# A change to a kernel

A Trainium2 kernel in raw Bass. Each change is traced through the code before it is run; then its result is given, and at the end why.

## The inputs

From the reference program:

~~~python
kernel_name = 'mk_adj_preln_d4_adj_r2_91ec05'
~~~

The reference program's inputs, by name, type and shape:

~~~text
x: float32 [4096, 128]
adj: float32 [4096, 4096]
L0_gnn_W: float32 [128, 128]
L0_gnn_b: float32 [128]
L1_gnn_weight: float32 [128, 128]
L1_gnn_bias: float32 [128]
L2_gnn_W: float32 [128, 128]
L2_gnn_b: float32 [128]
L3_gnn_weights: float32 [128, 128]
~~~

## The kernel

This version passes the check below. Parts that the changes do not touch are left out, as marked.

~~~python
import concourse.bass as bass
from concourse import mybir
from contextlib import ExitStack
FP32 = mybir.dt.float32
FP32R = mybir.dt.float32r
ALU = mybir.AluOpType
ACT = mybir.ActivationFunctionType
N = 4096
F = 128
P = 128
LAYERS = 4
SLAB = 512
SLABS = N // SLAB
TILES = SLAB // P
CHUNKS = N // SLAB
UNIT = 2 * SLAB
LAST = CHUNKS - 1
RING = 7
SPLIT = 4
RING_PER_SLAB = 2 * LAST
UNITS_PER_SLAB = 2 * CHUNKS
LN_EPS = 1e-5
TINY = 1e-15
TINY2 = TINY * TINY
MAXNORM = 1.0 - 1e-5
CLIP = 1.0 - 1e-7
ATANH_MAX = 6.1030338227611125
SERIES_BELOW = 0.25
SERIES = [1.0 / 11, 1.0 / 9, 1.0 / 7, 1.0 / 5, 1.0 / 3]
STEPS_AT = {0: ["stats"], 1: ["sum"], 2: ["turn_deg"], 3: ["deg1", "ln"], 5: ["rows"], 7: ["h", "scale", "own", "own"],
            8: ["turn_h"], 9: ["hT", "own_rows"], 10: ["times_w", "evac"], 11: ["s_next"]}
def first_pass(i):
# ... lines 33 to 35 left out
    steps, pos, own, turn = [], 0, 0, 0
    while pos <= 11 or below or late or above:
# ... lines 38 to 53 left out
        elif mine:
            steps.append(("below", mine.pop(0)))
        turn = 1 - turn
        pos += 1
    return steps
FIRST_PASS = [first_pass(i) for i in range(SLABS + 1)]
def ring_order():
    units = [u for steps in FIRST_PASS for name, u in steps if name in ("below", "above")]
    for i in range(SLABS - 3, -1, -1):
        units += [(i, c, h) for c in range(LAST - 1, i, -1) for h in range(2)]
    return units
def split_order():
    units = [u for steps in FIRST_PASS for name, u in steps if name in ("below", "own")]
    for i in range(SLABS - 2, -1, -1):
        units += [(i, c, h) for c in range(LAST, i, -1) for h in range(2)]
    return units
RING0 = ring_order()
SPLIT0 = split_order()
PASS1_RING = 2 * (6 * (SLABS - 1) + LAST)
PASS1_SPLIT = 2 * (SLABS * (SLABS - 1) // 2 + SLABS)
EVACS0 = 2 * SLABS - 1
ABOVE = [u for u in RING0[:PASS1_RING] if u[1] > u[0]]
AT = dict(turn_o=1, x=4, ln=6, h=8, turn_h=7, hT=10, times_w=9, s_next=12)
AT_HYP = dict(turn_o=1, relu=4, post1=5, post2=7, tanh=8, x=9, ln=11, h=12, turn_h=11, hT=14, times_w=13, s_next=15)
AT_HYP0 = dict(turn_o=1, relu=4, post1=4, post2=5, tanh=6, x=6, ln=7, h=8, turn_h=7, hT=9, times_w=9, s_next=11)
GROUPS = [(6, 2), (4, 2), (2, 2), (1, 1), (0, 1)]
PASS2 = len(SPLIT0) - PASS1_SPLIT
POST0 = dict(turn_o=0, x=3, ln=5, h=6, turn_h=5, hT=7, times_w=6, s_next=8)
POST0_LAST = dict(turn_o=1, x=4, ln=5, h=6, turn_h=5, hT=7, times_w=6, s_next=8)
HYP_PAIR = [9, 12, 14, 15, 17, 19]
HYP_ONE = [13, 15, 16, 17, 18, 19]
HYP_LAST = [8, 9, 10, 11, 12, 13]
def schedule():
    at = {}
    for n in range(SLABS):
        base, steps = (7 * n, POST0) if n < SLABS - 1 else (PASS2, POST0_LAST)
        for name, off in steps.items():
            at.setdefault(base + off, []).append((name, n))
    for q, (slab, width) in enumerate(GROUPS):
        n = LAST - slab
        base, offs = (7 * n, HYP_PAIR if width == 2 else HYP_ONE) if slab else (PASS2, HYP_LAST)
        for k, off in enumerate(offs):
            at.setdefault(base + off, []).append((f"hyp{k + 1}", q))
    return at
SCHEDULE = schedule()
def split_index(layer, slab, u):
    return layer * SLABS * UNITS_PER_SLAB + slab * UNITS_PER_SLAB + u
def ring_laps(layer, slab):
    return len(RING0) // RING + (layer - 1) * SLABS * RING_PER_SLAB // RING + slab * (RING_PER_SLAB // RING)
def evac_index(layer, slab):
    return EVACS0 + (layer - 1) * SLABS + slab
def slab0_chunks(layer):
    return list(range(LAST, -1, -1)) if layer == 1 else list(range(CHUNKS))
def place(layer, slab):
    return LAST - slab if layer == 1 else slab
def build(nc, adj, adj_rows, x_in, w_in, bias_in, out):
    ctx = ExitStack()
    with ctx:
        def sb(name, shape, dt=FP32):
            return ctx.enter_context(nc.sbuf_tensor(name, shape, dt))
        def pb(name, shape):
            return ctx.enter_context(nc.psum_tensor(name, shape, FP32))
        def sem(name):
            return ctx.enter_context(nc.semaphore(name))
        raw = sb("raw", [P, RING, UNIT])
        res = sb("res", [P, SLABS, 2 * UNIT])
        diag0 = sb("diag0", [P, 2 * UNIT])
        diag1 = sb("diag1", [P, 2 * UNIT])
        diag = [diag0, diag1]
        hi = sb("hi", [P, SPLIT, UNIT], FP32R)
        lo = sb("lo", [P, SPLIT, UNIT], FP32R)
        x = sb("x", [P, N // P, F])
        s_next = sb("s_next", [P, N // P, F])
        s_hi = sb("s_hi", [P, N // P, F], FP32R)
        s_lo = sb("s_lo", [P, N // P, F], FP32R)
        w = sb("w", [P, LAYERS, F])
        bias = sb("bias", [P, 3, F])
        hyp_b = sb("hyp_b", [P, 1, F])
        o_sb = sb("o_sb", [P, SLAB])
        h = sb("h", [P, TILES, F])
        hT = sb("hT", [P, SLAB])
        above = sb("above", [P, 2, TILES, CHUNKS])
        above_sum = sb("above_sum", [P, TILES])
# ... lines 137 to 142 left out
        deg1 = sb("deg1", [P, TILES])
        minus_half = sb("minus_half", [P, TILES])
        half = sb("half", [P, 2, 2 * TILES])
        stats = sb("stats", [P, TILES, 6])
        mv = sb("mv", [P, TILES, 2])
        var_eps = sb("var_eps", [P, TILES])
        rstd = sb("rstd", [P, TILES])
        ln_scale = sb("ln_scale", [P, TILES])
        ln_bias = sb("ln_bias", [P, TILES])
        spare = sb("spare", [P, 1])
        junk_a = diag1[:, 0:UNIT].rearrange("p (t f) -> p t f", f=F)
        junk_v = diag1[:, UNIT:2 * UNIT].rearrange("p (t f) -> p t f", f=F)
        sq = sb("sq", [P, 2, 2 * TILES])
        nrm = sb("nrm", [P, 2, 2 * TILES])
        hyp = sb("hyp", [P, 32, 2 * TILES])
        bstat = sb("bstat", [P, 16])
        acc = [pb(f"acc{b}", [P, SLAB]) for b in range(2)]
        row_ps = [pb(f"row_ps{b}", [P, SLAB]) for b in range(2)]
        deg_ps = pb("deg_ps", [P, TILES])
        o_ps = pb("o_ps", [P, TILES, P])
        h_ps = pb("h_ps", [P, SLAB])
        m_ps = pb("m_ps", [P, TILES, F])
        raw_landed = [sem(f"raw_landed{n}") for n in range(RING)]
        res_landed = sem("res_landed")
        diag_landed = sem("diag_landed")
# ... lines 168 to 175 left out
        s_hi_ready = sem("s_hi_ready")
# ... lines 177 to 188 left out
        post_tanh = sem("post_tanh")
        x_ready = sem("x_ready")
        stats_ready = sem("stats_ready")
        mv_ready = sem("mv_ready")
        var_ready = sem("var_ready")
        rstd_ready = sem("rstd_ready")
        scale_ready = sem("scale_ready")
        ln_ready = sem("ln_ready")
        h_ready = sem("h_ready")
        h_turned = sem("h_turned")
        hT_ready = sem("hT_ready")
        m_ready = sem("m_ready")
        hyp_sq = sem("hyp_sq")
        hyp_step = sem("hyp_step")
        hyp_to_pool = sem("hyp_to_pool")
        hyp_pow = sem("hyp_pow")
        hyp_to_act = sem("hyp_to_act")
        hyp_act = sem("hyp_act")
        m_copied = sem("m_copied")
        hyp_done = sem("hyp_done")
        bias_step = sem("bias_step")
        bias_pow = sem("bias_pow")
        bias_tanh = sem("bias_tanh")
        HYP_TO_ACT = 3 * len(GROUPS)
        HYP_TO_POOL = 2 * len(GROUPS)
        LINKS = {0: 1, 1: 6, 2: 1, 3: 0}
        def rows(t, slab, k=None):
            return t[:, bass.ds(slab * TILES, TILES), :] if k is None else t[:, bass.ds(slab * TILES + k, 1), :]
        def d_of(slab, k=None):
            return scale_d[:, bass.ds(slab * TILES, TILES)] if k is None else scale_d[:, bass.ds(slab * TILES + k, 1)]
        def source0(unit):
            i, c, hh = unit
            if c == LAST:
                return res[:, i, hh * UNIT:(hh + 1) * UNIT], res_landed, 16 * (i + 1)
            if c == i:
                return diag[i % 2][:, hh * UNIT:(hh + 1) * UNIT], diag_landed, 16 * (i + 1)
            n = RING0.index(unit) if c < i else len(RING0) - 1 - RING0[::-1].index(unit)
            return raw[:, n % RING, :], raw_landed[n % RING], 16 * (n // RING + 1)
        def source(layer, slab, u, chunks):
            c, hh = chunks[u // 2], u % 2
            if c == LAST:
                return res[:, bass.ds(slab, 1), hh * UNIT:(hh + 1) * UNIT], None, None
            r = u - (2 if LAST in chunks[:u // 2] else 0)
            return raw[:, r % RING:r % RING + 1, :], raw_landed[r % RING], (ring_laps(layer, slab) + r // RING + 1) * 16
        def slabs_of(eng, layer, body):
            body(layer, 0, slab0_chunks(layer))
            with eng.Fori(0, (SLABS - 2) // 2) as it:
                body(layer, it * 2 + 1, list(range(CHUNKS)), 1)
                body(layer, it * 2 + 2, list(range(CHUNKS)), 0)
            body(layer, SLABS - 1, list(range(CHUNKS)))
        def table(layer, slab):
            first = isinstance(slab, int) and slab == 0
            if layer == (2 if first else 1):
                return AT_HYP0 if first else AT_HYP
            return AT
        block = ctx.enter_context(nc.Block())
        @block.sync
        def _(sp):
            def load_unit(slot, row, user, used, landed, adj=adj):
                if user is not None:
                    sp.wait_ge(user, used)
                sp.dma_start(raw[:, slot, :], adj[bass.ds(row, P), :]).then_inc(landed, 16)
            def row_of(i, c, hh):
                return ((i * CHUNKS + c) * 2 + hh) * P
            def user_of(n):
                if n < PASS1_RING and RING0[n] in ABOVE:
                    return above_ready, ABOVE.index(RING0[n]) + 1
                return lo_ready, SPLIT0.index(RING0[n]) + 1
            def load0(n):
                user, used = user_of(n - RING) if n >= RING else (None, None)
                above = n < PASS1_RING and RING0[n] in ABOVE
                load_unit(n % RING, row_of(*RING0[n]), user, used, raw_landed[n % RING], adj_rows if above else adj)
# ... lines 261 to 279 left out
            def body(layer, slab, chunks, parity=None):
                skip = 2 if layer == 1 else 0
                first = isinstance(slab, int) and slab == 0
                for r, (c, hh) in enumerate((c, hh) for c in chunks if c != LAST for hh in range(2)):
                    if r >= RING:
                        u = r - RING + (skip if first else 0)
                        user, used = lo_ready, split_index(layer, slab, u) + 1
                    elif first and layer == 1:
                        user, used = user_of(len(RING0) - RING + r)
                    else:
                        user, used = lo_ready, split_index(layer, slab, r + RING + skip) - UNITS_PER_SLAB + 1
                    load_unit(r % RING, slab * (CHUNKS * 2 * P) + (c * 2 + hh) * P, user, used, raw_landed[r % RING])
            for layer in range(1, LAYERS):
                slabs_of(sp, layer, body)
        @block.scalar
        def _(act):
            def split_hi(src, landed, value, g, slot):
                if landed is not None:
                    act.wait_ge(landed, value)
                if not isinstance(g, int) or g >= SPLIT:
                    act.wait_ge(unit_used, g - SPLIT + 1)
                nc.scalar.copy(hi[:, slot:slot + 1, :] if len(src.shape) == 3 else hi[:, slot, :], src).then_inc(hi_ready, 1)
            def free_acc(units, bank, dst):
                act.wait_ge(unit_used, units)
                nc.scalar.copy(dst, acc[bank][:]).then_inc(acc_free, 1)
            def squares(src, kind, at):
                for k in range(TILES):
                    last = nc.scalar.activation(junk_a[:, kind * TILES + k, :], src[:, k:k + 1, :], ACT.Square,
                                                accum_out=sq[:, kind, at + k:at + k + 1])
                return last
            def h_step(p, slab):
                act.wait_ge(ln_ready, p + 1)
                if not isinstance(p, int) or p >= 1:
                    act.wait_ge(h_turned, p)
                for k in range(TILES):
                    last = nc.scalar.activation(h[:, k:k + 1, :], rows(x, slab, k), ACT.Relu,
                                                bias=ln_bias[:, k:k + 1], scale=ln_scale[:, k:k + 1])
                last.then_inc(h_ready, 1)
            def hT_step(p):
                act.wait_ge(h_turned, p + 1)
                if not isinstance(p, int) or p >= 1:
                    act.wait_ge(m_ready, p)
                nc.scalar.copy(hT[:], h_ps[:]).then_inc(hT_ready, 1)
            def s_next_step(p, slab, seen):
                act.wait_ge(m_ready, p + 1)
                if seen is not None:
                    act.wait_ge(s_lo_ready, seen)
                nc.scalar.copy(rows(s_next, slab), m_ps[:]).then_inc(m_copied, 1)
            def split_s(layer, slab):
                m = layer * SLABS + place(layer, slab)
                if layer == 1:
                    act.wait_ge(hyp_done, place(layer, slab) + 1)
                else:
                    act.wait_ge(m_copied, m + 1)
                nc.scalar.copy(rows(s_hi, slab), rows(s_next, slab)).then_inc(s_hi_ready, 1)
            def after(n, slab, at, table, layer):
                p = n + SLABS
                if at == table.get("relu"):
                    q = n - SLABS
                    act.wait_ge(o_turned, n + 1)
                    act.wait_ge(h_turned, p)
                    act.wait_ge(hyp_pow, HYP_TO_POOL + q)
                    nc.scalar.activation(h[:], o_ps[:], ACT.Relu).then_inc(relu_ready, 1)
                    squares(o_ps, 0, 0)
                    act.wait_ge(relu_ready, 2 * q + 1)
                    squares(h, 1, 0).then_inc(relu_ready, 1)
                if at == table.get("tanh"):
                    act.wait_ge(hyp_to_act, HYP_TO_ACT + n - SLABS + 1)
                    nc.scalar.activation(hyp[:, 2, 0:TILES], hyp[:, 1, 0:TILES], ACT.Tanh).then_inc(post_tanh, 1)
                if at == table["h"]:
                    h_step(p, slab)
                if at == table["hT"]:
                    hT_step(p)
                if at == table["s_next"]:
                    s_next_step(p, slab, layer * SLABS)
            def scheduled(t):
                for name, n in SCHEDULE.get(t, []):
                    if name[:3] != "hyp":
                        p, slab = n + SLABS, LAST - n
                        half_at = next(slab - s0 for s0, width in GROUPS if s0 <= slab < s0 + width) * TILES
                        q = next(q for q, (s0, width) in enumerate(GROUPS) if s0 <= slab < s0 + width)
                    else:
                        q = n
                        w4 = GROUPS[q][1] * TILES
                        V = lambda i: hyp[:, i, 0:w4]
                    if name == "h":
                        h_step(p, slab)
                        if q >= 1:
                            act.wait_ge(hyp_to_pool, 2 * q - 1)
                        act.wait_ge(h_ready, p + 1)
                        squares(h, 0, half_at).then_inc(hyp_sq, 1)
                    if name == "hT":
                        hT_step(p)
                    if name == "s_next":
                        s_next_step(p, slab, SLABS)
                        act.wait_ge(m_copied, p + 1)
                        squares(rows(s_next, slab), 1, half_at).then_inc(hyp_sq, 1)
                    if name == "hyp2":
                        act.wait_ge(hyp_to_act, 3 * q + 1)
                        nc.scalar.activation(V(1), V(0), ACT.Ln, bias=1.0)
                        nc.scalar.activation(V(2), V(0), ACT.Ln, bias=1.0, scale=-1.0).then_inc(hyp_act, 1)
                    if name == "hyp3":
                        act.wait_ge(hyp_to_act, 3 * q + 2)
                        nc.scalar.activation(V(8), V(7), ACT.Tanh).then_inc(hyp_act, 1)
                    if name == "hyp5":
                        act.wait_ge(hyp_pow, 2 * q + 2)
                        nc.scalar.activation(V(20), V(18), ACT.Ln, bias=1.0)
                        nc.scalar.activation(V(21), V(16), ACT.Ln).then_inc(hyp_act, 1)
                    if name == "hyp6":
                        act.wait_ge(hyp_to_act, 3 * q + 3)
                        for k in range(w4):
                            sk = rows(s_next, GROUPS[q][0], k)
                            last = nc.scalar.activation(sk, sk, ACT.Copy, scale=hyp[:, 24, k:k + 1])
                        last.then_inc(hyp_act, 1)
            act.wait_ge(pool_consts, 2)
            nc.scalar.copy(ident_r[:], ident[:])
            nc.scalar.mul(mean_r[:], ones[:], 1.0 / P).then_inc(act_consts, 1)
            act.wait_ge(consts_landed, 48)
            nc.scalar.activation(junk_a[:, 0, :], bias[:, 1, :], ACT.Square, accum_out=bstat[:, 0:1]).then_inc(bias_step, 1)
            act.wait_ge(bias_step, 3)
            nc.scalar.activation(bstat[:, 4:5], bstat[:, 3:4], ACT.Tanh).then_inc(bias_tanh, 1)
            def split0(g):
                src, landed, value = source0(SPLIT0[g])
                split_hi(src, landed, value, g, g % SPLIT)
# ... lines 404 to 460 left out
            def send(n, slab):
                act.wait_ge(x_ready, n + 1)
                act.dma_start(out[:, bass.ds(slab * TILES, TILES), :], rows(x, slab)).then_inc(out_landed, 16)
            for layer in range(1, LAYERS):
                slabs_of(act, layer, body)
# ... lines 466 to 471 left out
        def _(dve):
            steps = {}
            def link(s, ins, base=0):
                steps[s.name] = steps.get(s.name, 0) + 1
                ins.then_inc(s, 1)
                dve.wait_ge(s, base + steps[s.name])
            def split_lo(src, g, slot):
                dve.wait_ge(hi_ready, g + 1)
                flat = len(src.shape) == 2
                hs = hi[:, slot, :] if flat else hi[:, slot:slot + 1, :]
                ls = lo[:, slot, :] if flat else lo[:, slot:slot + 1, :]
                last = nc.vector.tensor_tensor(ls, src, hs.bitcast(FP32), ALU.subtract)
                last.then_inc(lo_ready, 1)
                return last
            def x_step(n, slab, layer):
                src = layer - 1
                base = (n - src * SLABS) * LINKS[src]
                if src != 1:
                    steps[post_step[src].name] = 0
                dve.wait_ge(o_turned, n + 1)
                xs = rows(x, slab)
                if src in (0, 2):
                    dve.wait_ge(h_turned, n + SLABS)
                    if src == 0 and n >= 1:
                        dve.wait_ge(hyp_sq, 2 * n - 1)
                    for k in range(TILES):
                        last = nc.vector.scalar_tensor_tensor(h[:, k:k + 1, :], o_ps[:, k:k + 1, :], d_of(slab, k),
                                                              bias[:, src:src + 1, :], ALU.mult, ALU.add)
                    link(post_step[src], last, base)
                    if src == 0:
                        last = nc.vector.scalar_tensor_tensor(xs, h[:], 0.0, xs, ALU.max, ALU.add)
                    else:
                        last = nc.vector.tensor_tensor(xs, h[:], xs, ALU.add)
                if src == 3:
                    last = nc.vector.scalar_tensor_tensor(xs, o_ps[:], 0.0, xs, ALU.max, ALU.add)
                if src == 1:
                    q = n - SLABS
                    st = post_step[1]
                    g, vn, rv, out_scale = (hyp[:, r, 0:TILES] for r in (6, 1, 8, 11))
                    dve.wait_ge(post_tanh, q + 1)
                    steps[st.name] = 4
                    link(st, nc.vector.scalar_tensor_tensor(hyp[:, 9, 0:TILES], hyp[:, 2, 0:TILES], MAXNORM, rv,
                                                            ALU.min, ALU.mult), base)
                    link(st, nc.vector.tensor_tensor(out_scale, hyp[:, 9, 0:TILES], g, ALU.mult), base)
                    for k in range(TILES):
                        xk = rows(x, slab, k)
                        last = nc.vector.scalar_tensor_tensor(xk, h[:, k:k + 1, :], hyp[:, 11, k:k + 1], xk,
                                                              ALU.mult, ALU.add)
                last.then_inc(x_ready, 1)
                assert steps[post_step[src].name] == LINKS[src], steps
            def carry_wait():
                nc.vector.memset(spare[:], 0.0)
            def post1_step(n):
                dve.wait_ge(relu_ready, 2 * (n - SLABS) + 2)
                nc.vector.tensor_scalar(sq[:, :, 0:TILES], sq[:, :, 0:TILES], TINY2, None,
                                        ALU.max).then_inc(hyp_to_pool, 1)
            def post2_step(n):
                q, st = n - SLABS, post_step[1]
                base = q * LINKS[1]
                steps[st.name] = 0
                un, rn = nrm[:, 0, 0:TILES], nrm[:, 1, 0:TILES]
                iu, g, v, vn, rv = (hyp[:, r, 0:TILES] for r in (4, 6, 7, 1, 8))
                dve.wait_ge(hyp_pow, HYP_TO_POOL + q + 1)
                link(st, nc.vector.reciprocal(iu, un), base)
                link(st, nc.vector.scalar_tensor_tensor(g, un, ATANH_MAX, iu, ALU.min, ALU.mult), base)
                link(st, nc.vector.tensor_tensor(v, g, rn, ALU.mult), base)
                nc.vector.tensor_scalar(vn, v, TINY, None, ALU.max).then_inc(hyp_to_act, 1)
                dve.wait_ge(hyp_to_act, HYP_TO_ACT + q + 1)
                link(st, nc.vector.reciprocal(rv, vn), base)
            def stats_step(p, slab, xr):
                if xr is not None:
                    dve.wait_ge(x_ready, xr)
                    carry_wait()
                for k in range(TILES):
                    last = nc.vector.bn_stats(stats[:, k, :], rows(x, slab, k))
                last.then_inc(stats_ready, 1)
                dve.wait_ge(stats_ready, p + 1)
# ... lines 549 to 552 left out
                dve.wait_ge(mv_ready, p + 1)
                nc.vector.tensor_scalar(var_eps[:], mv[:, :, 1], LN_EPS, None, ALU.add).then_inc(var_ready, 1)
            def ln_step(p, slab, layer):
                dve.wait_ge(rstd_ready, p + 1)
                if not isinstance(p, int) or p >= 1:
                    dve.wait_ge(h_ready, p)
                if layer == 2:
                    nc.vector.tensor_tensor(ln_scale[:], rstd[:], d_of(slab), ALU.mult).then_inc(scale_ready, 1)
                else:
                    nc.vector.tensor_copy(ln_scale[:], rstd[:]).then_inc(scale_ready, 1)
                dve.wait_ge(scale_ready, p + 1)
                nc.vector.scalar_tensor_tensor(ln_bias[:], mv[:, :, 0], -1.0, ln_scale[:], ALU.mult,
                                               ALU.mult).then_inc(ln_ready, 1)
            done = {"steps": 0, "seen": 0}
            def do(ins):
                ins.then_inc(hyp_step, 1)
                done["steps"] += 1
                return done["steps"]
            def needs(step):
                if step > done["seen"]:
                    dve.wait_ge(hyp_step, step)
                    done["seen"] = step
            def tt(o, a, b, op, need=0):
                needs(need)
                return do(nc.vector.tensor_tensor(o, a, b, op))
            def ts(o, a, s1, op0, need=0, s2=None, op1=None):
                needs(need)
                return do(nc.vector.tensor_scalar(o, a, s1, s2, op0, *([] if op1 is None else [op1])))
            def stt(o, a, s, b, op0, op1, need=0):
                needs(need)
                return do(nc.vector.scalar_tensor_tensor(o, a, s, b, op0, op1))
            def hyper(q, step):
                slab, width = GROUPS[q]
                w4 = width * TILES
                V = lambda i: hyp[:, i, 0:w4]
                h_norm, m_norm = nrm[:, 0, 0:w4], nrm[:, 1, 0:w4]
                if step == 1:
                    dve.wait_ge(hyp_sq, 2 * (LAST - slab) + 2)
                    for k in range(w4):
                        last = nc.vector.scalar_tensor_tensor(junk_v[:, k, :], rows(s_next, slab, k), 1.0, hyp_b[:],
                                                              ALU.mult, ALU.mult, accum_out=hyp[:, 3, k:k + 1])
                    do(last)
                    nc.vector.tensor_scalar(hyp[:, 4:6, 0:w4], sq[:, :, 0:w4], TINY2, None,
                                            ALU.max).then_inc(hyp_to_pool, 1)
                if step == 2:
                    dve.wait_ge(hyp_pow, 2 * q + 1)
                    nc.vector.tensor_scalar(V(0), h_norm, CLIP, None, ALU.min).then_inc(hyp_to_act, 1)
                    a = ts(V(12), V(4), SERIES[0], ALU.mult)
                    do(nc.vector.reciprocal(hyp[:, 9:11, 0:w4], nrm[:, :, 0:w4]))
                    for coef in SERIES[1:]:
                        a = stt(V(12), V(12), coef, V(4), ALU.add, ALU.mult, need=a)
                    ts(V(11), V(12), 1.0, ALU.add, need=a)
                if step == 3:
                    needs(done["steps"])
                    dve.wait_ge(hyp_act, 4 * q + 1)
                    a = tt(V(13), V(1), V(2), ALU.subtract)
                    a = stt(V(14), V(13), 0.5, V(9), ALU.mult, ALU.mult, need=a)
                    a = tt(V(12), V(11), V(14), ALU.subtract, need=a)
                    a = stt(V(12), h_norm, SERIES_BELOW, V(12), ALU.is_lt, ALU.mult, need=a)
                    a = tt(V(13), V(12), V(14), ALU.add, need=a)
                    needs(a)
                    nc.vector.tensor_tensor(V(7), V(13), m_norm, ALU.mult).then_inc(hyp_to_act, 1)
                if step == 4:
# ... lines 616 to 636 left out
                    b = tt(V(29), V(27), V(15), ALU.mult, need=b)
                    a = tt(V(30), V(29), V(28), ALU.add, need=b)
                    needs(a)
                    nc.vector.tensor_scalar(V(17), V(30), TINY2, None, ALU.max).then_inc(hyp_to_pool, 1)
                    dve.wait_ge(hyp_to_pool, 2 * q + 2)
                    a = ts(V(12), V(17), SERIES[0], ALU.mult)
                    for coef in SERIES[1:]:
                        a = stt(V(12), V(12), coef, V(17), ALU.add, ALU.mult, need=a)
                    ts(V(11), V(12), 1.0, ALU.add, need=a)
                if step == 5:
                    needs(done["steps"])
                    dve.wait_ge(hyp_pow, 2 * q + 2)
                    c = do(nc.vector.reciprocal(V(19), V(18)))
                    dve.wait_ge(hyp_act, 4 * q + 3)
                    a = stt(V(22), V(21), -0.5, V(20), ALU.mult, ALU.add)
                    a = stt(V(23), V(22), ATANH_MAX, V(19), ALU.min, ALU.mult, need=a)
                    b = tt(V(12), V(11), V(23), ALU.subtract, need=a)
                    b = stt(V(13), V(18), SERIES_BELOW, V(12), ALU.is_lt, ALU.mult, need=b)
                    b = tt(V(22), V(13), V(23), ALU.add, need=b)
                    tt(V(25), V(22), V(15), ALU.mult, need=b)
                    nc.vector.tensor_tensor(V(24), V(22), V(14), ALU.mult).then_inc(hyp_to_act, 1)
                if step == 6:
                    needs(done["steps"])
                    dve.wait_ge(hyp_act, 4 * q + 4)
                    for k in range(w4):
                        sk = rows(s_next, slab, k)
                        last = nc.vector.scalar_tensor_tensor(sk, hyp_b[:], hyp[:, 25, k:k + 1], sk, ALU.mult, ALU.add)
                        if k % TILES == TILES - 1:
                            last.then_inc(hyp_done, 1)
            def scheduled(t):
                for name, n in SCHEDULE.get(t, []):
                    if name == "x":
                        x_step(n, LAST - n, 1)
                        stats_step(n + SLABS, LAST - n, n + 1)
                    if name == "ln":
                        ln_step(n + SLABS, LAST - n, 1)
                    if name[:3] == "hyp":
                        hyper(n, int(name[3]))
            def after(n, slab, at, table, layer):
                p = n + SLABS
                if at == table.get("post1"):
                    post1_step(n)
                if at == table.get("post2"):
                    post2_step(n)
                if at == table["x"]:
                    x_step(n, slab, layer)
                    if layer < LAYERS:
                        stats_step(p, slab, n + 1)
                if layer < LAYERS and at == table["ln"]:
                    ln_step(p, slab, layer)
            def split_s(layer, slab):
                m = layer * SLABS + place(layer, slab)
                dve.wait_ge(s_hi_ready, m + 1)
                nc.vector.tensor_tensor(rows(s_lo, slab), rows(s_next, slab), rows(s_hi, slab).bitcast(FP32),
                                        ALU.subtract).then_inc(s_lo_ready, 1)
            nc.vector.memset(half[:], 0.5)
            nc.vector.memset(minus_half[:], -0.5).then_inc(dve_consts, 1)
            dve.wait_ge(bias_step, 1)
            nc.vector.tensor_scalar(bstat[:, 1:2], bstat[:, 0:1], TINY2, None, ALU.max).then_inc(bias_step, 1)
            dve.wait_ge(bias_pow, 1)
            nc.vector.tensor_scalar(bstat[:, 3:4], bstat[:, 2:3], 1.0, None, ALU.mult).then_inc(bias_step, 1)
# ... lines 698 to 706 left out
            nc.vector.scalar_tensor_tensor(junk_v[:, 0, :], hyp_b[:, 0, :], 1.0, hyp_b[:, 0, :], ALU.mult, ALU.mult,
                                           accum_out=bstat[:, 8:9]).then_inc(bias_step, 1)
            dve.wait_ge(bias_step, 8)
            nc.vector.tensor_scalar(bstat[:, 9:10], bstat[:, 8:9], -1.0, 1.0, ALU.mult, ALU.add).then_inc(bias_step, 1)
            dve.wait_ge(bias_step, 9)
            dve.wait_ge(consts_landed, 48)
            stats_step(0, 0, None)
            ln_step(0, 0, 0)
            def add_rows(src, landed, value, fresh=False, final=False):
                dve.wait_ge(landed, value)
                a, b = src[:, 0:SLAB], src[:, SLAB:UNIT]
                if fresh:
                    link(row_step, nc.vector.tensor_tensor(row_part[:], a, b, ALU.add))
                    return
                link(row_step, nc.vector.tensor_tensor(row_part[:], row_part[:], a, ALU.add))
                last = nc.vector.tensor_tensor(row_part[:], row_part[:], b, ALU.add)
                if final:
                    last.then_inc(rows_summed, 1)
                else:
                    link(row_step, last)
            def split0(g):
                src, _, _ = source0(SPLIT0[g])
                split_lo(src, g, g % SPLIT)
            for i in range(SLABS + 1):
                for name, unit in FIRST_PASS[i]:
# ... lines 732 to 751 left out
                    if name == "sum":
                        k = i - 1
                        if k >= 1:
                            below = [SPLIT0.index(u) for n, u in FIRST_PASS[k] if n == "below"]
                            dve.wait_ge(unit_used, max(below) + 1)
                            nc.vector.tensor_tensor(row_part[:], row_part[:], row_ps[k % 2][:],
                                                    ALU.add).then_inc(rows_summed, 1)
                        if k < LAST - 1:
                            dve.wait_ge(above_ready, sum(2 * (LAST - 1 - j) for j in range(k + 1)))
                            nc.vector.tensor_reduce(above_sum[:], above[:, k % 2, :, k + 1:LAST], mybir.AxisListType.X,
                                                    ALU.add).then_inc(above_summed, 1)
                    if name == "deg1":
                        dve.wait_ge(deg_ready, i)
                        if i - 1 < LAST - 1:
                            dve.wait_ge(above_summed, i)
                            nc.vector.scalar_tensor_tensor(deg1[:], deg_ps[:], 1.0, above_sum[:], ALU.add,
                                                           ALU.add).then_inc(deg1_ready, 1)
                        else:
                            nc.vector.tensor_scalar(deg1[:], deg_ps[:], 1.0, None, ALU.add).then_inc(deg1_ready, 1)
            def second_unit(gg):
                split0(gg)
                for e in range(SLABS, EVACS0 - 1):
                    slab = SLABS - 2 - (e - SLABS)
                    end = PASS1_SPLIT + (LAST - slab) * (SLABS - slab)
                    if gg == end + SPLIT - 2:
                        join(e, slab, end)
            def join(e, slab, units):
                dve.wait_ge(unit_used, units)
                part = rows(s_next, slab).rearrange("p t f -> p (t f)")
                nc.vector.tensor_tensor(part, part, acc[e % 2][:], ALU.add).then_inc(acc_free, 1)
            dve.wait_ge(acc_free, SLABS)
            for u in range(PASS2):
# ... lines 784 to 804 left out
        def _(pe):
            def contract(bank, c, hh, slot, first, last_unit, g, rows_to=None, rowsum=None):
# ... lines 807 to 819 left out
                return last
            def turn_o(n, slab, own, src):
                pe.wait_ge(x_ready, n) if not isinstance(n, int) or n >= 1 else None
                for k in range(TILES):
                    last = nc.tensor.matmul(o_ps[:, k, :], src(k), ident[:], is_transpose=True, start=k == 0,
                                            stop=(not own) and k == TILES - 1)
                if own:
                    flat = o_ps[:].rearrange("p t f -> p (t f)")
                    nc.tensor.matmul(flat, ident_r[:], rows(s_hi, slab).rearrange("p t f -> p (t f)"), start=False, stop=False)
                    last = nc.tensor.matmul(flat, ident_r[:], rows(s_lo, slab).rearrange("p t f -> p (t f)"), start=False, stop=True)
                last.then_inc(o_turned, 1)
            def turn_h(p):
                pe.wait_ge(h_ready, p + 1)
                if not isinstance(p, int) or p >= 1:
                    pe.wait_ge(hT_ready, p)
                for k in range(TILES):
                    last = nc.tensor.matmul(h_ps[:, k * P:(k + 1) * P], h[:, k, :], ident[:], is_transpose=True,
                                            start=k == 0, stop=k == TILES - 1)
                last.then_inc(h_turned, 1)
            def times_w(p, layer):
                pe.wait_ge(hT_ready, p + 1)
                if not isinstance(p, int) or p >= 1:
                    pe.wait_ge(m_copied, p)
                for k in range(TILES):
                    last = nc.tensor.matmul(m_ps[:, k, :], hT[:, k * P:(k + 1) * P], w[:, layer, :],
                                            start=k == 0, stop=k == TILES - 1)
                last.then_inc(m_ready, 1)
            def after(n, slab, at, table, layer):
                if at == table["turn_o"]:
                    pe.wait_ge(acc_free, EVACS0 - SLABS + n + 1)
                    turn_o(n, slab, layer == 3, lambda k: o_sb[:, k * P:(k + 1) * P])
                if layer < LAYERS and at == table["turn_h"]:
                    turn_h(n + SLABS)
                if layer < LAYERS and at == table["times_w"]:
                    times_w(n + SLABS, layer)
            def scheduled(t):
                for name, n in SCHEDULE.get(t, []):
                    slab = LAST - n
                    if name == "turn_o":
                        pe.wait_ge(acc_free, SLABS + n)
                        turn_o(n, slab, True, lambda k: s_next[:, slab * TILES + k, :])
                    if name == "turn_h":
                        turn_h(n + SLABS)
                    if name == "times_w":
                        times_w(n + SLABS, 1)
# ... lines 865 to 895 left out
            def second_unit(gg):
                i, c, hh = SPLIT0[gg]
                e = SLABS + (SLABS - 2 - i)
                if c == LAST and hh == 0:
                    pe.wait_ge(acc_free, e - 1)
                end = c == i + 1 and hh == 1
                contract(e % 2, c, hh, gg % SPLIT, c == LAST and hh == 0, end, gg)
# ... lines 903 to 926 left out
        def _(pool):
            nc.gpsimd.memset(ones[:], 1.0).then_inc(pool_consts, 1)
            pool.wait_ge(pool_consts, 1)
            nc.gpsimd.affine_select(out=ident[:], in_=ones[:], compare_op=ALU.is_equal, fill=0.0, base=0,
                                    pattern=[[-1, P]], channel_multiplier=1).then_inc(pool_consts, 1)
            pool.wait_ge(dve_consts, 1)
            pool.wait_ge(bias_step, 2)
            nc.gpsimd.tensor_tensor(bstat[:, 2:3], bstat[:, 1:2], half[:, 0, 0:1], ALU.pow).then_inc(bias_pow, 1)
            def d_step(i):
                pool.wait_ge(deg1_ready, i + 1)
                nc.gpsimd.tensor_tensor(d_of(i), deg1[:], minus_half[:], ALU.pow).then_inc(d_ready, 1)
            def rstd_step(p):
                pool.wait_ge(var_ready, p + 1)
                nc.gpsimd.tensor_tensor(rstd[:], var_eps[:], minus_half[:], ALU.pow).then_inc(rstd_ready, 1)
            rstd_step(0)
            for i in range(SLABS):
# ... lines 943 to 947 left out
            for t in sorted(SCHEDULE):
                for name, n in SCHEDULE[t]:
                    if name == "x":
                        rstd_step(n + SLABS)
                    if name == "hyp1":
                        w4 = GROUPS[n][1] * TILES
                        pool.wait_ge(hyp_to_pool, 2 * n + 1)
                        nc.gpsimd.tensor_tensor(nrm[:, :, 0:w4], hyp[:, 4:6, 0:w4], half[:, :, 0:w4],
                                                ALU.pow).then_inc(hyp_pow, 1)
                    if name == "hyp4":
                        w4 = GROUPS[n][1] * TILES
                        pool.wait_ge(hyp_to_pool, 2 * n + 2)
                        nc.gpsimd.tensor_tensor(hyp[:, 18, 0:w4], hyp[:, 17, 0:w4], half[:, 0, 0:w4],
                                                ALU.pow).then_inc(hyp_pow, 1)
            with pool.Fori(0, SLABS) as it:
                pool.wait_ge(hyp_to_pool, it + HYP_TO_POOL + 1)
                nc.gpsimd.tensor_tensor(nrm[:, :, 0:TILES], sq[:, :, 0:TILES], half[:, :, 0:TILES],
                                        ALU.pow).then_inc(hyp_pow, 1)
                rstd_step(it + 2 * SLABS)
            with pool.Fori(0, SLABS) as it:
                rstd_step(it + 3 * SLABS)
def kernel(x, adj, L0_gnn_W, L0_gnn_b, L1_gnn_weight, L1_gnn_bias, L2_gnn_W, L2_gnn_b, L3_gnn_weights):
    import numpy as np
    import concourse.bacc as bacc
    from concourse.bass_utils import run_bass_kernel_spmd
    a = np.asarray(adj).reshape(SLABS, SLAB, CHUNKS, 2, 2, P).transpose(0, 2, 3, 5, 4, 1)
    b = np.asarray(adj).reshape(SLABS, 2, 2, P, CHUNKS, SLAB).transpose(0, 4, 1, 3, 2, 5)
    arrays = {
        "adj_units": np.ascontiguousarray(a).reshape(SLABS * CHUNKS * 2 * P, UNIT),
# ... lines 977 to 985 left out
    aps = [nc.dram_tensor(k, v.shape, FP32, kind="ExternalInput").ap() for k, v in arrays.items()]
    out = nc.dram_tensor("out_rows", (P, N // P, F), FP32, kind="ExternalOutput").ap()
# ... lines 988 to 992 left out
~~~

## The check

Each version is built for the chip and then run in the instruction-level simulator with its race detector on. The run must end, and the outputs must be finite and agree with the reference within bounds. A version can fail by a data race, a semaphore race, a deadlock, NaN or inf, wrong values, a read of memory that it has not written, or a refusal by the build. The simulator fills memory that was never written with NaN and refuses most reads of bytes that still belong to an earlier tile.

## Change 1, to the kernel above

~~~diff
--- before.py
+++ after.py
@@ -76,24 +76,22 @@
 AT = dict(turn_o=1, x=4, ln=6, h=8, turn_h=7, hT=10, times_w=9, s_next=12)
 AT_HYP = dict(turn_o=1, relu=4, post1=5, post2=7, tanh=8, x=9, ln=11, h=12, turn_h=11, hT=14, times_w=13, s_next=15)
 AT_HYP0 = dict(turn_o=1, relu=4, post1=4, post2=5, tanh=6, x=6, ln=7, h=8, turn_h=7, hT=9, times_w=9, s_next=11)
-GROUPS = [(6, 2), (4, 2), (2, 2), (1, 1), (0, 1)]
+GROUPS = [(6, 2), (4, 2), (2, 2), (0, 2)]
 PASS2 = len(SPLIT0) - PASS1_SPLIT
-POST0 = dict(turn_o=0, x=3, ln=5, h=6, turn_h=5, hT=7, times_w=6, s_next=8)
-POST0_LAST = dict(turn_o=1, x=4, ln=5, h=6, turn_h=5, hT=7, times_w=6, s_next=8)
-HYP_PAIR = [9, 12, 14, 15, 17, 19]
-HYP_ONE = [13, 15, 16, 17, 18, 19]
-HYP_LAST = [8, 9, 10, 11, 12, 13]
+POST0_FROM = [0, 5, 10, 15, 22, 31, 44, PASS2]
+POST0 = dict(turn_o=0, x=4, ln=6, h=9, turn_h=8, hT=12, times_w=11, s_next=15)
+POST0_LAST = dict(turn_o=1, x=3, ln=4, h=5, turn_h=4, hT=6, times_w=5, s_next=7)
+HYP_FROM = [20, 34, 48, PASS2 + 7]
+HYP = dict(hyp1=0, hyp2=2, logs=5, hyp3=5, tanh=8, hyp4=8, logs_sum=10, hyp5=10, times_m=13, hyp6=13)
+HYP_LAST = dict(hyp1=0, hyp2=1, logs=1, hyp3=2, tanh=2, hyp4=2, logs_sum=3, hyp5=3, times_m=4, hyp6=4)
 def schedule():
     at = {}
-    for n in range(SLABS):
-        base, steps = (7 * n, POST0) if n < SLABS - 1 else (PASS2, POST0_LAST)
-        for name, off in steps.items():
+    for n, base in enumerate(POST0_FROM):
+        for name, off in (POST0 if n < SLABS - 1 else POST0_LAST).items():
             at.setdefault(base + off, []).append((name, n))
-    for q, (slab, width) in enumerate(GROUPS):
-        n = LAST - slab
-        base, offs = (7 * n, HYP_PAIR if width == 2 else HYP_ONE) if slab else (PASS2, HYP_LAST)
-        for k, off in enumerate(offs):
-            at.setdefault(base + off, []).append((f"hyp{k + 1}", q))
+    for q, base in enumerate(HYP_FROM):
+        for name, off in (HYP if q < len(GROUPS) - 1 else HYP_LAST).items():
+            at.setdefault(base + off, []).append((name, q))
     return at
 SCHEDULE = schedule()
 def split_index(layer, slab, u):
@@ -120,6 +118,7 @@
         diag0 = sb("diag0", [P, 2 * UNIT])
         diag1 = sb("diag1", [P, 2 * UNIT])
         diag = [diag0, diag1]
+        scaled = diag0[:, 0:SLAB].rearrange("p (t f) -> p t f", f=F)
         hi = sb("hi", [P, SPLIT, UNIT], FP32R)
         lo = sb("lo", [P, SPLIT, UNIT], FP32R)
         x = sb("x", [P, N // P, F])
@@ -152,7 +151,7 @@
         spare = sb("spare", [P, 1])
         junk_a = diag1[:, 0:UNIT].rearrange("p (t f) -> p t f", f=F)
         junk_v = diag1[:, UNIT:2 * UNIT].rearrange("p (t f) -> p t f", f=F)
-        sq = sb("sq", [P, 2, 2 * TILES])
+        sq = sb("sq", [P, 2, 2, 2 * TILES])
         nrm = sb("nrm", [P, 2, 2 * TILES])
         hyp = sb("hyp", [P, 32, 2 * TILES])
         bstat = sb("bstat", [P, 16])
@@ -198,7 +197,8 @@
         h_turned = sem("h_turned")
         hT_ready = sem("hT_ready")
         m_ready = sem("m_ready")
-        hyp_sq = sem("hyp_sq")
+        h_squared = sem("h_squared")
+        m_squared = sem("m_squared")
         hyp_step = sem("hyp_step")
         hyp_to_pool = sem("hyp_to_pool")
         hyp_pow = sem("hyp_pow")
@@ -302,10 +302,10 @@
             def free_acc(units, bank, dst):
                 act.wait_ge(unit_used, units)
                 nc.scalar.copy(dst, acc[bank][:]).then_inc(acc_free, 1)
-            def squares(src, kind, at):
+            def squares(src, kind, at, group=0):
                 for k in range(TILES):
                     last = nc.scalar.activation(junk_a[:, kind * TILES + k, :], src[:, k:k + 1, :], ACT.Square,
-                                                accum_out=sq[:, kind, at + k:at + k + 1])
+                                                accum_out=sq[:, group, kind, at + k:at + k + 1])
                 return last
             def h_step(p, slab):
                 act.wait_ge(ln_ready, p + 1)
@@ -354,7 +354,7 @@
                     s_next_step(p, slab, layer * SLABS)
             def scheduled(t):
                 for name, n in SCHEDULE.get(t, []):
-                    if name[:3] != "hyp":
+                    if name in POST0:
                         p, slab = n + SLABS, LAST - n
                         half_at = next(slab - s0 for s0, width in GROUPS if s0 <= slab < s0 + width) * TILES
                         q = next(q for q, (s0, width) in enumerate(GROUPS) if s0 <= slab < s0 + width)
@@ -364,28 +364,28 @@
                         V = lambda i: hyp[:, i, 0:w4]
                     if name == "h":
                         h_step(p, slab)
-                        if q >= 1:
-                            act.wait_ge(hyp_to_pool, 2 * q - 1)
+                        if q >= 2:
+                            act.wait_ge(hyp_to_pool, 2 * q - 3)
                         act.wait_ge(h_ready, p + 1)
-                        squares(h, 0, half_at).then_inc(hyp_sq, 1)
+                        squares(h, 0, half_at, q % 2).then_inc(h_squared, 1)
                     if name == "hT":
                         hT_step(p)
                     if name == "s_next":
                         s_next_step(p, slab, SLABS)
                         act.wait_ge(m_copied, p + 1)
-                        squares(rows(s_next, slab), 1, half_at).then_inc(hyp_sq, 1)
-                    if name == "hyp2":
+                        squares(rows(s_next, slab), 1, half_at, q % 2).then_inc(m_squared, 1)
+                    if name == "logs":
                         act.wait_ge(hyp_to_act, 3 * q + 1)
                         nc.scalar.activation(V(1), V(0), ACT.Ln, bias=1.0)
                         nc.scalar.activation(V(2), V(0), ACT.Ln, bias=1.0, scale=-1.0).then_inc(hyp_act, 1)
-                    if name == "hyp3":
+                    if name == "tanh":
                         act.wait_ge(hyp_to_act, 3 * q + 2)
                         nc.scalar.activation(V(8), V(7), ACT.Tanh).then_inc(hyp_act, 1)
-                    if name == "hyp5":
+                    if name == "logs_sum":
                         act.wait_ge(hyp_pow, 2 * q + 2)
                         nc.scalar.activation(V(20), V(18), ACT.Ln, bias=1.0)
                         nc.scalar.activation(V(21), V(16), ACT.Ln).then_inc(hyp_act, 1)
-                    if name == "hyp6":
+                    if name == "times_m":
                         act.wait_ge(hyp_to_act, 3 * q + 3)
                         for k in range(w4):
                             sk = rows(s_next, GROUPS[q][0], k)
@@ -491,17 +491,14 @@
                 dve.wait_ge(o_turned, n + 1)
                 xs = rows(x, slab)
                 if src in (0, 2):
-                    dve.wait_ge(h_turned, n + SLABS)
-                    if src == 0 and n >= 1:
-                        dve.wait_ge(hyp_sq, 2 * n - 1)
                     for k in range(TILES):
-                        last = nc.vector.scalar_tensor_tensor(h[:, k:k + 1, :], o_ps[:, k:k + 1, :], d_of(slab, k),
+                        last = nc.vector.scalar_tensor_tensor(scaled[:, k:k + 1, :], o_ps[:, k:k + 1, :], d_of(slab, k),
                                                               bias[:, src:src + 1, :], ALU.mult, ALU.add)
                     link(post_step[src], last, base)
                     if src == 0:
-                        last = nc.vector.scalar_tensor_tensor(xs, h[:], 0.0, xs, ALU.max, ALU.add)
+                        last = nc.vector.scalar_tensor_tensor(xs, scaled, 0.0, xs, ALU.max, ALU.add)
                     else:
-                        last = nc.vector.tensor_tensor(xs, h[:], xs, ALU.add)
+                        last = nc.vector.tensor_tensor(xs, scaled, xs, ALU.add)
                 if src == 3:
                     last = nc.vector.scalar_tensor_tensor(xs, o_ps[:], 0.0, xs, ALU.max, ALU.add)
                 if src == 1:
@@ -523,7 +520,7 @@
                 nc.vector.memset(spare[:], 0.0)
             def post1_step(n):
                 dve.wait_ge(relu_ready, 2 * (n - SLABS) + 2)
-                nc.vector.tensor_scalar(sq[:, :, 0:TILES], sq[:, :, 0:TILES], TINY2, None,
+                nc.vector.tensor_scalar(sq[:, 0, :, 0:TILES], sq[:, 0, :, 0:TILES], TINY2, None,
                                         ALU.max).then_inc(hyp_to_pool, 1)
             def post2_step(n):
                 q, st = n - SLABS, post_step[1]
@@ -587,12 +584,13 @@
                 V = lambda i: hyp[:, i, 0:w4]
                 h_norm, m_norm = nrm[:, 0, 0:w4], nrm[:, 1, 0:w4]
                 if step == 1:
-                    dve.wait_ge(hyp_sq, 2 * (LAST - slab) + 2)
+                    dve.wait_ge(h_squared, LAST - slab + 1)
+                    dve.wait_ge(m_squared, LAST - slab + 1)
                     for k in range(w4):
                         last = nc.vector.scalar_tensor_tensor(junk_v[:, k, :], rows(s_next, slab, k), 1.0, hyp_b[:],
                                                               ALU.mult, ALU.mult, accum_out=hyp[:, 3, k:k + 1])
                     do(last)
-                    nc.vector.tensor_scalar(hyp[:, 4:6, 0:w4], sq[:, :, 0:w4], TINY2, None,
+                    nc.vector.tensor_scalar(hyp[:, 4:6, 0:w4], sq[:, q % 2, :, 0:w4], TINY2, None,
                                             ALU.max).then_inc(hyp_to_pool, 1)
                 if step == 2:
                     dve.wait_ge(hyp_pow, 2 * q + 1)
@@ -658,7 +656,7 @@
                 if step == 6:
                     needs(done["steps"])
                     dve.wait_ge(hyp_act, 4 * q + 4)
-                    for k in range(w4):
+                    for k in [j * TILES + t for j in reversed(range(width)) for t in range(TILES)]:
                         sk = rows(s_next, slab, k)
                         last = nc.vector.scalar_tensor_tensor(sk, hyp_b[:], hyp[:, 25, k:k + 1], sk, ALU.mult, ALU.add)
                         if k % TILES == TILES - 1:
@@ -961,7 +959,7 @@
                                                 ALU.pow).then_inc(hyp_pow, 1)
             with pool.Fori(0, SLABS) as it:
                 pool.wait_ge(hyp_to_pool, it + HYP_TO_POOL + 1)
-                nc.gpsimd.tensor_tensor(nrm[:, :, 0:TILES], sq[:, :, 0:TILES], half[:, :, 0:TILES],
+                nc.gpsimd.tensor_tensor(nrm[:, :, 0:TILES], sq[:, 0, :, 0:TILES], half[:, :, 0:TILES],
                                         ALU.pow).then_inc(hyp_pow, 1)
                 rstd_step(it + 2 * SLABS)
             with pool.Fori(0, SLABS) as it:
~~~

### Trace

1. The diff, in order.
- Schedule: `GROUPS` becomes four pairs. `POST0`, `POST0_LAST`, `POST0_FROM`, `HYP_FROM`, `HYP`, `HYP_LAST` replace the old offsets. ACT's parts get names of their own.
- `scaled`: a [P, 4, 128] view of `diag0[:, 0:512]`.
- `sq` gains a group axis of 2.
- `hyp_sq` becomes `h_squared` and `m_squared`.
- ACT: `squares` takes a group; the reuse wait is `2 * q - 3` for q >= 2; branches are renamed.
- DVE `x_step`: sources 0 and 2 write `scaled`, not `h`; the waits on `h_turned` and `hyp_sq` go.
- `post1_step`, `hyper` step 1 and the last Pool loop index `sq`.
- `hyper` step 6 walks the two slabs of a pair in reverse.

2. Times. `PASS2` = 2*(7+6+5+4+3+2+1) = 56. Post bases are 0, 5, 10, 15, 22, 31, 44, 56. x falls at 4, 9, 14, 19, 26, 35, 48, 59; ln at 6, 11, 16, 21, 28, 37, 50, 60; s_next at 15, 20, 25, 30, 37, 46, 59, 63. Groups run 20..33, 34..47, 48..61, 63..67, so none overlap. The last time is 67, below the old 69.

3. Do names reach the right branches? ACT tests `name in POST0`; "tanh", "logs", "logs_sum" and "times_m" are not keys there, so q = n <= 3. DVE takes `name[:3] == "hyp"` and none of the new ACT names begins so. PE does not match "times_m" with "times_w". Pool matches hyp1 and hyp4. At 65 the insertion order gives DVE hyp3, then hyp4. At 48 both DVE and Pool take x before hyp1, since post steps are appended first.

4. Group counts. hyp_to_pool is raised at 20, 28, 34, 42, 48, 56, 63, 65, agreeing with 2q+1 and 2q+2. hyp_to_act is raised at 22, 25, 30 and so on, agreeing with 3q+1..3. ACT raises hyp_act as logs, tanh, logs_sum, times_m, agreeing with the printed 4q+1, 4q+3, 4q+4. Totals are `HYP_TO_POOL` = 8 and `HYP_TO_ACT` = 12, derived from `len(GROUPS)`, so layer 1's `HYP_TO_POOL + q` still counts from the end of the groups.

5. Can `sq` be overwritten early? q=2 first writes half 0 at h(4), time 31, after `hyp_to_pool >= 1`, the clamp of q=0. q=3 first writes half 1 at h(6), time 53, after >= 3, the clamp of q=1. Kind 1 squares follow on the same ACT queue. Step 1 for slab 6 needs both counts at 2, and for slab 0 at 8; each new semaphore has one increment per slab, eight in all. `relu` reuses half 0 only after hyp_pow 8. Every column read was written: half_at is 0 or 4 and w4 is 8. Closed.

6. Does `scaled` meet a live diagonal? Only i = 0, 2, 4, 6 use diag0; c == LAST goes to `res`, so i = 7 does not. ACT's reads are the `split_hi` copies, and DVE waits `hi_ready` for each in pass 1 before it reaches x_step. DVE's own reads are covered by its `acc_free` wait before pass 2. Later layers read `res` and `raw`. The next x_step's rewrite comes after `stats_step` with xr = n+1, which waits for x_ready. Within a step `link(post_step[src], ...)` separates the write from the read. Printed lines show no other use of diag0.

7. What did the removed waits also order? `h` no longer has a DVE writer in sources 0 and 2; h_step waits h_turned p, and ACT's squares of h are covered by the `unit_used` waits of its later splits. The x rows matter too: x_step(0) overwrites slab 7, read by h_step 7. It waits o_turned 1; PE's turn_o(0) multiplies s_hi of slab 7, which derives from that h, so the read finished. For n = 16 the last ln_step (p = 23) waited `h_ready` 23. ln_scale and ln_bias keep their `h_ready` p wait; var_eps and rstd pass through rstd_ready and var_ready, with ln(n) always before x(n+1). Closed.

8. Can the joins deadlock with turn_o? Joins fall at unit end+2: 4, 8, 14, 22, 32, 44; the turns at 5, 10, 15, 22, 31, 44. The tight one is n = 5: PE at 31 waits for a join that DVE issues at 32. It needs units through 29, and hi/lo slots for unit 32 need unit 28 used. PE has contracted through at least 30 by then. DVE up to 32 waits on ACT to 30 (logs_sum), and ACT's s_next(3) needs PE's times_w at 26. No cycle.

9. PE runs one time before ACT: turn_h at 8 against h at 9, times_w at 11 against hT at 12. ACT at t needs the slot of unit t-4, already contracted. The one crossing the end of pass 2 is n = 6: PE times_w at 55 waits for ACT's hT at 56, the first tail time. ACT's hT needs h_turned from PE at 52, and unit 55's split needs unit 51 used. Would ACT wait for unit 55 before its tail? The lines around that tail are left out; in the printed code the late joins belong to DVE, and nothing makes ACT wait for the end.

10. Tail: x(7) at 59 needs turn_o at 57, which waits acc_free 15, the final join. That line is left out. h(7) at 61 precedes times_m(2) on ACT and needs ln(7) at DVE 60; hyp6(2) at DVE 61 follows, so no cycle. s_next(7) and hyp1(3) both sit at 63 on different engines, in one direction.

11. Step 6 order: k = 4..7 then 0..3, raising hyp_done at k = 7 and k = 3. For (0, 2) that is slab 1 as count 7, slab 0 as count 8. `split_s` waits `place + 1` = 7 for slab 1 and 8 for slab 0. With a pair now last, the reversed order makes the wait exact.

12. Widths: w4 = 8 fits junk_v (8*128 = UNIT), `hyp` and `nrm`. `sq` grows 64 bytes a partition. `scaled` is SBUF fp32, legal for a DVE input or output, and starts at partition 0 like its partners.

13. The riskiest access is DVE's write into diag0 through `scaled`, closed by the `hi_ready` and `acc_free` waits; the crossing at 55/56 is the remaining doubt, on unseen lines. No fault was found in printed lines, so the forecast is a pass.

Verdict before the run: it passes the check (chance of passing: 80 in 100).

### Result

The version passed the check.

## Why change 1 passed

A near version failed with a data race:

~~~text
RaceCondition: Single-core race (core 0)
READ(s_next) without proper synchronization with prior op WRITE(s_next) which is DVE instruction #694, but this READ is only synchronized with DVE instructions through #693.
Prior Instruction I-4905 : DVE TensorScalarPtr out=[dt.float32@s_next_set+1536:[[4096, 128], [1, 128]]] in=[dt.float32@hyp_b_set:[[128, 128], [1, 128]], dt.float32@hyp_set+204:[[256, 128], [1, 1]], dt.float32@s_next_set+1536:[[4096, 128], [1, 128]]] op0=AluOpType.mult reverse0=False op1=AluOpType.add reverse1=False apply_transpose=False is_tensor_scalar_addr=False is_scalar_tensor_tensor=True is_tensor_tensor_scan=False negate_second_output=False 
[cut]
~~~

From that version to this one:

~~~diff
--- before.py
+++ after.py
@@ -657,5 +657,5 @@
                     needs(done["steps"])
                     dve.wait_ge(hyp_act, 4 * q + 4)
-                    for k in range(w4):
+                    for k in [j * TILES + t for j in reversed(range(width)) for t in range(TILES)]:
                         sk = rows(s_next, slab, k)
                         last = nc.vector.scalar_tensor_tensor(sk, hyp_b[:], hyp[:, 25, k:k + 1], sk, ALU.mult, ALU.add)
~~~

The likeliest break was the pair order in `hyper` step 6. `hyp_done` counts finished slabs, and `split_s` waits `place(layer, slab) + 1`, where layer 1 gives `LAST - slab`. So slab 3 waits for 5 and slab 2 for 6. With `reversed(range(width))`, group (2, 2) finishes k = 4..7 (slab 3) as count 5, then k = 0..3 (slab 2) as count 6. Each count then covers the slab that waits on it.

The near version used `range(w4)`: slab 2 raised count 5 at k = 3, before slab 3 was written. The message fits in element offsets: `s_next_set+1536` is row 12, that is slab 3's first tile, and `hyp_set+204` is 25 * 8 + 4, so k = 4. The read is covered through #693, likely k = 3, while the write is #694. The reader is cut off; likely it is ACT's `split_s`.

The old kernel had the same forward order for its pairs. There group 2's `hyp6` fell at 35 + 19 = 54, before `PASS2` = 56; now it falls at 48 + 13 = 61. The earlier write likely protected it, but where ACT splits is left out. The deciding rule, count against slab, comes from the code; the message confirms it.

On a chip. No chip run of this version is shown, and a pass in the simulator leaves that open.

The trace in hindsight. The forecast was right. Step 11 decided it: the count and the wait agree only with the reversed order. It worked out the last pair (0, 2), while the near version's message points to group (2, 2), slab 3; the same arithmetic gives counts 5 and 6 there. Step 13 ranked the `scaled` write into `diag0` as the riskiest access, though the near run broke at `s_next`. Step 1 has a small slip: the Pool loop that indexes `sq` is the last but one; the last only calls `rstd_step`. Step 8 leaves out that DVE's join at 32 also waits, through `hi_ready` in `split_lo`, for ACT's split of unit 32; no cycle follows from it in the printed code. Steps 9 and 10 rested on left-out lines for the tail and the final join; the pass settles those doubts for the simulator.

To carry over. When a schedule change moves or regroups producers that share one counting semaphore, check that they finish in the order in which each consumer's wait value assumes, for every group and not only the last.
